# A change to a kernel

A Trainium2 kernel in raw Bass. Each change is traced through the code before it is run; then its result is given, and at the end why.

## The inputs

From the reference program:

~~~python
kernel_name = 'mk_adj_resnorm_d1_adj_256_2992c4'
_drawn_inputs = setup_inputs
def setup_inputs(seed: int = 0):
    np.random.seed(seed)
    _w = jnp.asarray
    def _rec_inputs():
        import jax
        import jax.numpy as jnp
        _gk = jax.random.key(seed)
        x = -0.000929 + 1 * jax.random.normal(jax.random.fold_in(_gk, 1), (8192, 256), jnp.float32)
        _a = jax.random.bernoulli(jax.random.fold_in(_gk, 2), 0.000976562, (8192, 8192))
        _a = jnp.logical_or(_a, jnp.swapaxes(_a, -1, -2))
        _a = jnp.logical_or(_a, jnp.eye(8192, dtype=bool))
        adj = _a.astype(jnp.int32)
        return x, adj
    x, adj = _rec_inputs()
    def _L0_gnn_setup():
        import jax, jax.numpy as jnp
        import numpy as np
        N = 4096
        IN_F = 256
        OUT_F = 64
        HEADS = 4
        NEG_SLOPE = 0.2
        key = jax.random.key(seed)
        k1, k2, k3, k4 = jax.random.split(key, 4)
        x = jax.random.normal(k1, (N, IN_F), dtype=jnp.float32)
        W = jax.random.normal(k2, (HEADS, IN_F, OUT_F), dtype=jnp.float32) * (1.0 / np.sqrt(IN_F))
        a = jax.random.normal(k3, (HEADS, 2 * OUT_F), dtype=jnp.float32) * (1.0 / np.sqrt(2 * OUT_F))
        adj_matrix = jax.random.randint(k4, (N, N), 0, 2, dtype=jnp.int32)
        return {'x': x, 'W': W, 'a': a, 'adj_matrix': adj_matrix}
    _L0_gnn_all = _L0_gnn_setup()
    _L0_gnn_in = {k: v for k, v in _L0_gnn_all.items() if k in ('W', 'a', )}
    del _L0_gnn_all
    return {
        "x": x,
        "adj": adj,
        "L0_gnn_W": _L0_gnn_in["W"],
        "L0_gnn_a": _L0_gnn_in["a"],
    }
def setup_inputs(seed=0):
    import zlib
    import numpy as np
    out = dict(_drawn_inputs(seed))
    spreads = {}
    factors = {}
    for name, (base, spread) in spreads.items():
        noise = np.random.default_rng([zlib.crc32(name.encode()), seed]).standard_normal(out[name].shape)
        drawn = base * np.exp(spread * noise) if base else spread * noise
        out[name] = jnp.asarray(drawn.astype(out[name].dtype))
    for name, factor in factors.items():
        out[name] = (out[name] * factor).astype(out[name].dtype)
    return out
~~~

## The kernel

This version passes the check below. Parts that the changes do not touch are left out, as marked.

~~~python
import concourse.bass as bass
from concourse import mybir
from contextlib import ExitStack
def gat_residual_norm(nc: bass.Bass, x: bass.AP, adj: bass.AP, W: bass.AP, a: bass.AP, out: bass.AP):
    fp32 = mybir.dt.float32
    fp16 = mybir.dt.float16
    fp8 = mybir.dt.float8e5
    fp8e4 = mybir.dt.float8e4
    u32 = mybir.dt.uint32
    i32 = mybir.dt.int32
    i8 = mybir.dt.int8
    u8 = mybir.dt.uint8
    ALU = mybir.AluOpType
    ACT = mybir.ActivationFunctionType
    AX = mybir.AxisListType
    RMAX = bass.bass_isa.ReduceOp.max
    P = 128
    N, F = x.shape
    H, _, O = W.shape
    B = 4
    T = 8
    CW = B * P
    RW = T * P
    NG = N // CW
    NC = N // RW
    NP = NC * H
    R = N // P
    KF = F // P
# ... lines 29 to 38 stand in the diff
    EPS = 1e-5
    LOW = 2.0 ** 14
    EDGE = (0x40404040, 0x04040404)
    assert N % RW == 0 and F == KF * P and H == 4 and H * O == F and NG % NB == 0
    ctx = ExitStack()
    with ctx:
        def sb(name, shape, dt):
            return ctx.enter_context(nc.sbuf_tensor(name, shape, dt))
        def sem(name):
            return ctx.enter_context(nc.semaphore(name))
        AT = sb("AT", [P, NG, B, 2, P], u32)
        raw = sb("raw", [P, 4, B, CW], i32)
        nat = sb("nat", [P, 2, CW, B], u8)
        d_all = sb("d_all", [P, R, H], fp32)
        ab = sb("ab", [P, R, H, 2], fp32)
        ident = sb("ident", [P, P], fp32)
        mx = sb("mx", [P, H], fp32)
# ... lines 56 to 65 left out
        big = sb("big", [P, 26224], fp32)
        def words(start, n):
            return big[:, start:start + n]
        sgn = words(0, 4096).bitcast(i8).rearrange("p (n b i) -> p n b i", n=NB, b=B)
        srow = words(4096, 2048).rearrange("p (n i) -> p n i", n=2)
        neg = words(6144, 4096).bitcast(fp8).rearrange("p (n b i) -> p n b i", n=NB, b=B)
        VR = 10240
        Vr = words(VR, 8320).bitcast(fp16)
        u = words(18560, 1040).rearrange("p (q v) -> p q v", v=VO)
        y = [words(start, 2048).rearrange("p (t f) -> p t f", t=T) for start in (19600, 21648)]
        XW = B * F
# ... lines 77 to 85 stand in the diff
        xg = [late[:, n * XW:(n + 1) * XW].rearrange("p (b f) -> p b f", b=B) for n in range(NX)]
        UW = B * H * VO
        U1, U2 = [[late[:, n * UW:(n + 1) * UW].rearrange("p (h b v) -> p h b v", b=B, h=H) for n in ns] for ns in ((0, 1), (2, 3))]
        acc = ctx.enter_context(nc.psum_tensor("acc", [P, 6, 512], fp32))
        tp = ctx.enter_context(nc.psum_tensor("tp", [P, 2, 512], fp32))
        s_dram = nc.dram_tensor("s_rows", [H, N], fp32, kind="Internal").ap()
        v_dram = nc.dram_tensor("v_parts", [H, NG, P, SV], fp16, kind="Internal").ap()
        w_in = sem("w_in")
        a_in = sem("a_in")
        x_in = [sem(f"x_in{n}") for n in range(NX)]
        ident_set = sem("ident_set")
        prod_done = sem("prod_done")
        wx_done = sem("wx_done")
        xTp_done = sem("xTp_done")
        xT_done = sem("xT_done")
        thin_done = sem("thin_done")
        sd_done = sem("sd_done")
        sdT_done = sem("sdT_done")
        s_kept = sem("s_kept")
        proj_done = sem("proj_done")
        mx_done = sem("mx_done")
# ... lines 107 to 112 left out
        s_out = [sem(f"s_out{n}") for n in range(NS)]
# ... lines 114 to 121 left out
        tp_done = sem("tp_done")
        at_done = sem("at_done")
# ... lines 124 to 138 left out
        added = sem("added")
# ... lines 140 to 150 left out
        adj_v = adj.rearrange("(c p t) (g w) -> c g p t w", p=P, t=B, w=CW)
        x_v = x.rearrange("(g b p) f -> g p b f", p=P, b=B)
        res_v = x.rearrange("(c t p) f -> c p t f", p=P, t=T)
        out_v = out.rearrange("(c t p) f -> c p t f", p=P, t=T)
        s_v = s_dram.rearrange("h (c w) -> h c w", w=RW)
# ... lines 156 to 158 left out
        dflat = d_all[:, :, :].rearrange("p r h -> p (r h)")
        pair = tp[:, :, :].rearrange("p n i -> p (n i)")
        def word(t, n):
            return t[:, n].rearrange("p b i -> p (b i)").bitcast(u32)
        def edges(g):
            return AT[:, g].rearrange("p b s i -> p (b s i)")
        def xt_of(n):
            return acc[:, 2 * n:2 * n + 2, :].rearrange("p k n -> p (k n)").rearrange("p (b h o) -> p h b o", b=B, h=H)
        def e_row(e, g):
            return e[:, g * B:(g + 1) * B, :].rearrange("p b h -> p h b")
        def e_of(e, g):
            return e_row(e, g).unsqueeze(3).broadcast_to([P, H, B, O])
# ... lines 171 to 175 left out
            q = t * 2 + cd
            return q // 3, (q % 3) * 2 * VO
        PIECES = ((0, 6), (6, 12), (12, 15), (15, 16))
        PART_OF_ROWS = (0, 0, 0, 1, 1, 1, 2, 2)
        def acc_piece(piece, part):
            q0, q1 = PIECES[piece]
            n = min(3, q1 - q0)
            v = acc[:, q0 // 3:(q1 + 2) // 3, 0:n * 2 * VO].rearrange("p k (s n) -> p k s n", s=n)
            return v[:, :, :, part * VO:(part + 1) * VO]
        def u_piece(piece):
# ... lines 186 to 204 stand in the diff
            return v_out[stage(g)], 16 * (g // 3 + 1)
# ... lines 206 to 217 stand in the diff
        def _(sp):
            for k in range(KF):
                sp.dma_start(Wx[:, k, 0:F].rearrange("p (h o) -> p h o", h=H),
                             W[:, k * P:(k + 1) * P, :].rearrange("h p o -> p h o")).then_inc(w_in, 16)
            sp.dma_start(aB, a.rearrange("(q h) n -> q h n", q=1).broadcast_to([P, H, 2 * O])).then_inc(a_in, 16)
            def load(c, u):
                sp.wait_ge(conv_done, c * UN + u + 1)
                sp.dma_start(raw[:, u % 4], adj_v[2 * c + u % 2, u // 2]).then_inc(raw_in[u % 4], 16)
            def load_x(g):
                sp.dma_start(xg[g % NX], x_v[g]).then_inc(x_in[g % NX], 16)
            def load_rows(c, h):
                sp.dma_start(srow[:, h % 2, :], s_v[h, c].partition_broadcast(P)).then_inc(row_in[h % 2], 16)
            def load_V(h, g):
# ... lines 231 to 243 stand in the diff
                sp.dma_start(v_dram[:, g].rearrange("h p v -> p h v"),
                             Vst[stage(g)].rearrange("p h b v -> p h (b v)")).then_inc(v_out[stage(g)], 16)
                for k in made_with(g):
                    load(0, k + 4)
                if g == 6:
                    for n in range(NS):
                        sp.wait_ge(s_out[n], 16 * NG // NS)
                    sp.wait_ge(proj_done, 6)
                    load_rows(0, 0)
                for q in range(NG):
# ... lines 254 to 261 left out
            def chunk(c, first=False, more=2):
                for h in range(H):
                    for g in range(NG):
                        s = h * NG + g
                        z = s - 2
                        if not (first and z < 0) and not (more == 0 and h == H - 1 and g >= 2):
                            sp.wait_ge(sums_done, 4 * NG * c + z + 5)
                            load_V((z // NG + 1) % H, z % NG)
                        if g == 3 and h < H - 1:
                            load_rows(c, h + 1)
                        if g == 3 and h == H - 1 and more:
                            load_rows(c + 1, 0)
                        for k in made_at(first, s):
                            ahead = (k + 4) // UN + 1
                            if ahead <= more:
                                load(c + ahead, (k + 4) % UN)
            chunk(0, first=True)
            with sp.Fori(1, NC - 2) as c:
                chunk(c)
            chunk(NC - 2, more=1)
            chunk(NC - 1, more=0)
        @block.gpsimd
        def _(pool):
            nc.gpsimd.memset(ident[:, :], 0.0).then_inc(ident_set, 1)
            pool.wait_ge(ident_set, 1)
            nc.gpsimd.affine_select(out=ident[:, :], in_=ident[:, :], compare_op=ALU.not_equal, fill=1.0,
                                    base=0, pattern=[[-1, P]], channel_multiplier=1).then_inc(ident_set, 1)
            nc.gpsimd.memset(half[:, :], -0.5).then_inc(ident_set, 1)
            pool.wait_ge(mx_done, 1)
            nc.gpsimd.partition_all_reduce(M[:, :], mx[:, :], P, RMAX).then_inc(M_done, 1)
            pool.wait_ge(scaled, 2)
            for g in range(NG):
                if g > 1:
                    pool.wait_ge(lo_done, g - 1)
                nc.gpsimd.tensor_copy(U1[g % 2][:, :, :, O], e_row(e1, g)).then_inc(ecol_done, 1)
                nc.gpsimd.tensor_copy(U2[g % 2][:, :, :, O], e_row(e2, g)).then_inc(ecol_done, 1)
            def load_res(c, n):
                pool.dma_start(y[n], res_v[c]).then_inc(res_in[n], 16)
            def deviation(c):
                pool.wait_ge(mv_done, c + 1)
                pool.sem_inc(pool_passed, 1)
                nc.gpsimd.tensor_scalar(rstd[:, :], mv[:, :, 1], EPS, None, ALU.add).then_inc(pow_done, 1)
                pool.wait_ge(pow_done, 2 * c + 1)
                nc.gpsimd.tensor_tensor(out=rstd[:, :], in0=rstd[:, :], in1=half[:, :], op=ALU.pow).then_inc(pow_done, 1)
                nc.gpsimd.tensor_scalar(shift[:, :], mv[:, :, 0], -1.0, None, ALU.mult).then_inc(shift_done, 1)
                pool.wait_ge(pow_done, 2 * c + 2)
                pool.wait_ge(shift_done, 2 * c + 1)
                nc.gpsimd.tensor_tensor(out=shift[:, :], in0=shift[:, :], in1=rstd[:, :], op=ALU.mult).then_inc(shift_done, 1)
# ... lines 310 to 319 left out
            def shares(p):
                w = ab[:, p // H * T:(p // H + 1) * T, p % H, :]
                pool.wait_ge(u_done, 3 * p + 6)
                nc.gpsimd.tensor_tensor(out=wden[:, :, :], in0=sums4()[:, :, :, O], in1=w, op=ALU.mult).then_inc(wden_done, 1)
                pool.wait_ge(wden_done, p + 1)
                nc.gpsimd.tensor_tensor(out=den[:, :], in0=wden[:, :, 0], in1=wden[:, :, 1], op=ALU.add).then_inc(den_done, 1)
                pool.wait_ge(rden_done, p + 1)
                nc.gpsimd.tensor_tensor(out=share[:, :, :], in0=w, in1=rden[:, :].unsqueeze(2).broadcast_to([P, T, 2]),
                                        op=ALU.mult).then_inc(share_done, 1)
            for c in range(NC):
                if c:
                    shares(c * H - 1)
                if c > 1:
                    store(c - 2, c % 2)
# ... lines 334 to 342 stand in the diff
            store(NC - 1, (NC - 1) % 2)
# ... lines 344 to 352 stand in the diff
                                     ACT.Copy).then_inc(at_done, 1)
            for g in range(NG):
# ... lines 355 to 367 stand in the diff
            nc.scalar.activation(e1, dM, ACT.Exp).then_inc(exp_done, 1)
            nc.scalar.activation(ab[:, :, :, 0], tN, ACT.Exp)
            nc.scalar.activation(ab[:, :, :, 1], tP, ACT.Exp).then_inc(ab_done, 1)
            def sign(g, h, b):
                r = (g * B + b) * H + h
                return nc.scalar.activation(sgn[:, g % NB, b, :], srow[:, h % 2, :], ACT.Sign,
                                            bias=dflat[:, r:r + 1], scale=-1.0)
            for g in range(NG):
                n = g % 2
                act.wait_ge(U_done, 2 * g + 2)
                act.wait_ge(ecol_done, 2 * g + 2)
                if g > 2:
                    act.wait_ge(*staged(g - 3))
# ... lines 381 to 387 stand in the diff
                    keep_first(k)
                if g in SIGNS_WITH:
                    z = SIGNS_WITH[g]
                    act.wait_ge(nd_done, 1)
                    act.wait_ge(proj_done, 4)
                    act.wait_ge(row_in[0], 16)
                    for b in range(scalar_blocks(z)):
                        ins = sign(z, 0, b)
                    ins.then_inc(sgn_done, 1)
            def low(p, part):
# ... lines 398 to 401 left out
                if isinstance(p, int) and p == 0 and part == 0:
                    act.wait_ge(*staged(NG - 2))
                if part == 0:
                    act.wait_ge(added, p + 1)
                for piece in ((0,), (1,), (2, 3))[part]:
                    ins = nc.scalar.activation(u_piece(piece), acc_piece(piece, 1), ACT.Copy, scale=1.0 / LOW)
                ins.then_inc(low_done, 1)
            def normalise(c, n, ts):
                if ts:
                    act.wait_ge(shift_done, 2 * c + 2)
# ... lines 412 to 437 stand in the diff
                chunk(2 * i, 0)
                chunk(2 * i + 1, 1)
            chunk(NC - 2, 0)
            chunk(NC - 1, 1, last=True)
            for part in range(3):
                low(NP - 1, part)
            normalise(NC - 1, (NC - 1) % 2, range(T))
        @block.vector
        def _(dve):
            dve.sem_inc(conv_done, 4)
            dve.sem_inc(sums_done, 4)
            dve.sem_inc(neg_done, 4)
            dve.sem_inc(u_done, 3)
            dve.sem_inc(added, 1)
            dve.sem_inc(at_done, 2)
# ... lines 453 to 463 stand in the diff
                nc.vector.tensor_reduce(Wx[:, :, F + n * H:F + (n + 1) * H], prod, AX.X, ALU.add).then_inc(wx_done, 1)
            def convert(k, u, plane):
                dve.wait_ge(raw_in[u % 4], 16 * (k // 4) + 16 if isinstance(k, int) else 4 * (k - u % 4) + 16)
                dve.wait_ge(tp_done, k + 1)
                dve.sem_inc(dve_passed, 1)
                to = nat[:, u % 2].rearrange("p (z w) t -> p z t w", z=2)
                of = raw[:, u % 4].rearrange("p t (z w) -> p z t w", z=2)
                if plane == 0:
# ... lines 472 to 501 stand in the diff
            nc.vector.tensor_tensor(out=tM, in0=s_all, in1=Mb, op=ALU.add).then_inc(exp_in, 1)
            dve.wait_ge(exp_in, 2)
            nc.vector.tensor_scalar(dflat, dflat, -1.0, None, ALU.mult).then_inc(nd_done, 1)
            nc.vector.tensor_scalar(tN, tM, 1.0 - SLOPE, 0.0, ALU.mult, ALU.min).then_inc(exp_in, 1)
            nc.vector.tensor_scalar(tP, tM, SLOPE - 1.0, 0.0, ALU.mult, ALU.min).then_inc(exp_in, 1)
            dve.wait_ge(exp_done, 2)
            nc.vector.tensor_scalar(e1, e1, LOW, None, ALU.mult).then_inc(scaled, 1)
            nc.vector.tensor_scalar(e2, e2, LOW, None, ALU.mult).then_inc(scaled, 1)
            dve.wait_ge(scaled, 2)
            def table(g):
# ... lines 512 to 515 left out
                nc.vector.tensor_tensor(out=U1[n][:, :, :, 0:O], in0=xt_of(n), in1=e_of(e1, g), op=ALU.mult).then_inc(U_done, 1)
                nc.vector.tensor_tensor(out=U2[n][:, :, :, 0:O], in0=xt_of(n), in1=e_of(e2, g), op=ALU.mult).then_inc(U_done, 1)
            def lows(g):
                n, z = g % 2, stage(g)
                dve.wait_ge(hi_done, 2 * g + 2)
                nc.vector.scalar_tensor_tensor(out=V_part(z, 1), in0=V_part(z, 0), scalar=-LOW, in1=rows_of(U1[n]),
                                               op0=ALU.mult, op1=ALU.add)
                nc.vector.scalar_tensor_tensor(out=V_part(z, 3), in0=V_part(z, 2), scalar=-LOW, in1=rows_of(U2[n]),
                                               op0=ALU.mult, op1=ALU.add).then_inc(lo_done, 1)
            for g in range(NG):
                table(g)
                if g:
                    lows(g - 1)
                for k in made_with(g):
                    convert(k, k, 0)
# ... lines 531 to 539 stand in the diff
                ins.then_inc(cmp_done, 1)
            def masks_of(n, g, plane, cmps, kept):
                dve.wait_ge(at_done, kept)
                dve.wait_ge(cmp_done, cmps)
                dve.wait_ge(sgn_done, n + 1)
                nc.vector.scalar_tensor_tensor(out=word(sgn, g % NB), in0=word(sgn, g % NB), scalar=EDGE[plane], in1=edges(g),
                                               op0=ALU.bitwise_and, op1=ALU.bitwise_and).then_inc(pos_done, 1)
            def rest_of(n, g, plane, kept):
                dve.wait_ge(at_done, kept)
                dve.wait_ge(sums_done, n + 1)
                dve.wait_ge(pos_done, n + 1)
                nc.vector.scalar_tensor_tensor(out=word(neg, g % NB), in0=edges(g), scalar=EDGE[plane], in1=word(sgn, g % NB),
                                               op0=ALU.bitwise_and, op1=ALU.bitwise_xor).then_inc(neg_done, 1)
            def high(p, part):
                dve.wait_ge(low_done, 3 * p + part + 1)
                for piece in ((0,), (1,), (2, 3))[part]:
                    ins = nc.vector.tensor_tensor(out=u_piece(piece), in0=u_piece(piece), in1=acc_piece(piece, 0), op=ALU.add)
                ins.then_inc(u_done, 1)
# ... lines 558 to 560 left out
            def weigh(p):
                dve.wait_ge(share_done, p + 1)
                u4 = sums4()[:, :, :, 0:O]
                nc.vector.tensor_tensor(out=u4, in0=u4, in1=share[:, :, :].unsqueeze(3).broadcast_to([P, T, 2, O]),
                                        op=ALU.mult).then_inc(wu_done, 1)
            def add_pos(p, ec, eh, n):
                dve.wait_ge(res_in[n], 8 * (ec - n) + 16)
                dve.wait_ge(wu_done, p + 1)
                yh = y[n][:, :, eh * O:(eh + 1) * O]
                nc.vector.tensor_tensor(out=yh, in0=yh, in1=sums4()[:, :, 0, 0:O], op=ALU.add).then_inc(half_added, 1)
            def add_neg(p, eh, n):
                dve.wait_ge(half_added, p + 1)
# ... lines 573 to 579 stand in the diff
                dve.wait_ge(stats_done, T * c + T)
                dve.sem_inc(dve_passed, 1)
# ... lines 582 to 588 stand in the diff
                    for g in range(NG):
                        s = h * NG + g
                        n = c * H * NG + s
# ... lines 592 to 608 stand in the diff
                            elif more:
                                convert(UN * (c + 1) + k, k, 1 - plane)
                        rest_of(n, g, plane, last[g])
                        if ended:
# ... lines 613 to 635 stand in the diff
            chunk(NC - 2, 0)
            chunk(NC - 1, 1, more=False)
            for part in range(3):
                high(NP - 1, part)
            w = ab[:, R - T:R, H - 1, :]
            dve.wait_ge(u_done, 3 * NP + 3)
            nc.vector.tensor_tensor(out=wden[:, :, :], in0=sums4()[:, :, :, O], in1=w, op=ALU.mult).then_inc(wden_done, 1)
            dve.wait_ge(wden_done, NP)
            nc.vector.tensor_tensor(out=den[:, :], in0=wden[:, :, 0], in1=wden[:, :, 1], op=ALU.add).then_inc(den_done, 1)
            inverse(NP - 1)
            dve.wait_ge(rden_done, NP)
# ... lines 647 to 649 left out
            add_pos(NP - 1, NC - 1, H - 1, 1)
            add_neg(NP - 1, H - 1, 1)
            moments(NC - 1, 1, range(T))
            spread(NC - 1)
        @block.tensor
        def _(pe):
            pe.wait_ge(ident_set, 3)
            def turn_x(g):
                n = g % 2
                pe.wait_ge(x_in[g % NX], 16 * (g // NX) + 16)
                if g > 1:
                    pe.wait_ge(xT_done, g - 1)
                for k in range(KF):
# ... lines 663 to 680 stand in the diff
                if g > 1:
                    pe.wait_ge(U_done, 2 * g - 2)
                for b in range(B):
                    for k in range(KF):
                        ins = nc.tensor.matmul(acc[:, 2 * n + b // 2, b % 2 * F:b % 2 * F + F], xT[g][:, k, b, :], Wx[:, k, 0:F],
                                               start=(k == 0), stop=(k == KF - 1))
                ins.then_inc(proj_done, 1)
            def turn_alone(k):
                pe.wait_ge(conv_done, k + 5)
                pe.wait_ge(at_done, k + 1)
                for b in range(B):
                    ins = nc.tensor.transpose(tp[:, k % 2, b * P:(b + 1) * P], natw[k % 2][:, b * P:(b + 1) * P], ident[:, :])
                ins.then_inc(tp_done, 1)
            def turn_masks(k, u):
                pe.wait_ge(conv_done, k + 5)
                pe.wait_ge(at_done, k + 2 - u % 2)
                for b in range(B):
# ... lines 698 to 714 stand in the diff
                if 0 < g < NG - 1:
                    project(g + 1)
                for k in made_with(g):
                    turn_alone(k)
            def sums(p, g):
                pe.wait_ge(pos_done, p * NG + g + 1)
                pe.wait_ge(v_in[g], 16 * p + 16)
                pe.sem_inc(pe_passed, 1)
                opened = set()
                def add(b, cd, t):
                    m = (pos, neg)[cd]
# ... lines 726 to 729 left out
                    return nc.tensor.matmul(acc[:, k, o:o + 2 * VO], m[:, g % NB, b, t * P:(t + 1) * P], Vr[:, v:v + 2 * VO],
                                            start=opens, stop=False, skip_group_check=True)
                if g in (0, NG - 1):
                    pe.wait_ge(neg_done, p * NG + g + 5)
                    pe.sem_inc(pe_passed, 1)
                    for t in range(T):
# ... lines 736 to 738 left out
                        for b in range(B):
                            for cd in range(2):
                                ins = add(b, cd, t)
                        if g == NG - 1 and t in (2, 5):
                            ins.then_inc(part_done, 1)
                else:
                    for cd in range(2):
# ... lines 746 to 748 left out
                        for b in range(B):
                            for t in range(T):
                                ins = add(b, cd, t)
                ins.then_inc(sums_done, 1)
            def one_pass(p, units):
                for g in range(NG):
                    for k, u in units(g):
                        turn_masks(k, u)
                    sums(p, g)
            for g in range(NG):
                for k in made_at(True, g):
# ... lines 760 to 768 stand in the diff
_OUTS = [((8192, 256), 'float32')]
def kernel(**inputs):
    import numpy as _np
    import concourse.bacc as _bacc
    from concourse import mybir as _mybir
    from concourse.bass_utils import run_bass_kernel_spmd as _run
    nc = _bacc.Bacc("TRN2", target_bir_lowering=False, num_devices=1)
    arrays, args = {}, []
    for name in _INS:
        a = _np.ascontiguousarray(inputs[name])
# ... lines 779 to 786 left out
~~~

## The check

Each version is built for the chip and then run in the instruction-level simulator with its race detector on. The run must end, and the outputs must be finite and agree with the reference within bounds. A version can fail by a data race, a semaphore race, a deadlock, NaN or inf, wrong values, a read of memory that it has not written, or a refusal by the build. The simulator fills memory that was never written with NaN and refuses most reads of bytes that still belong to an earlier tile. The race detector takes semaphore waits and drains, with what follows from them, as order. Queue order serves between TensorE's matmuls and transposes, except in the row-tile case below; on another engine it does not order a compute instruction's write after an earlier compute instruction's read, whatever the distance. It also counts as data races, when nothing orders them, two engines on one PSUM bank and 32-partition quadrant, reads included; two matmuls from different row tiles of one tiling mode into one bank and quadrant; and two Pool instructions in which different Q7 cores both read or both write the same 16 partitions, the cores being counted from each operand's start partition. A wait on an engine's compute instruction covers its earlier compute instructions. Most reads of SBUF or PSUM bytes last written under another tensor's name are refused, padding included.

## Change 1, to the kernel above

~~~diff
--- before.py
+++ after.py
@@ -29,10 +29,11 @@
     VO = O + 1
     HV = 4 * VO
     SV = B * HV
-    WX = F + 2 * H
+    WX = F + P // 4
+    NQ = NG // 4
     NB = 4
     NX = 4
-    NS = 4
+    NS = 2
     UN = 2 * NG
     HALF = NG // 2
     SLOPE = 0.2
@@ -77,9 +78,9 @@
         xT = [words(g * XW, XW).rearrange("p (k b q) -> p k b q", k=KF, b=B) for g in range(NG)]
         Vst = [words(start, 2080).bitcast(fp16).rearrange("p (h b v) -> p h b v", h=H, b=B) for start in (16384, 18464, 24144)]
         Wx = words(20544, KF * WX).rearrange("p (k n) -> p k n", k=KF)
-        aB = words(21072, H * 2 * O).rearrange("p (h n) -> p h n", h=H)
-        prod = words(21584, KF * F).rearrange("p (k h o) -> p k h o", k=KF, h=H)
-        sd = [words(24144 + n * CW, CW)[0:2 * H, :] for n in range(NS)]
+        aB = words(21120, H * 2 * O).rearrange("p (h n) -> p h n", h=H)
+        prod = words(21632, KF * F).rearrange("p (k h o) -> p k h o", k=KF, h=H)
+        sd = [words(24144 + n * CW, CW) for n in range(NS)]
         s_all, dM, tM, tN, tP, e2 = [words(22608 + n * R * H, R * H).rearrange("p (r h) -> p r h", h=H) for n in range(6)]
         e1 = dM
         late = AT[:, HALF:NG].rearrange("p g b s i -> p (g b s i)").bitcast(fp32)
@@ -186,19 +187,14 @@
             q0, q1 = PIECES[piece]
             n = min(3, q1 - q0)
             return u[:, q0:q1, :].rearrange("p (k s) v -> p k s v", s=n)
-        def scalar_blocks(g):
-            return B - g % 2
         def made_at(first, s):
             if not first:
                 return [s // 2] if s % 2 == 0 else []
             if s < NG:
                 return [k - UN for k in range(NG, UN) if (k - NG) * 4 // 5 == s]
             return [k for k in range(UN) if k * 3 // 2 == s - NG]
-        EARLY = 6
-        def made_early(g):
-            return [k for k in range(EARLY) if 2 * k + 4 == g]
         def made_with(g):
-            return [k for k in range(EARLY, NG) if -(-(k - EARLY) * 8 // 5) == g]
+            return [g]
         def stage(g):
             return (g + 2) % 3
         def staged(g):
@@ -206,12 +202,29 @@
         def last_x_under(q):
             return min(NG, -(-(VR + (q + 1) * SV // 2) // XW)) - 1
         SIGNS_WITH = {9: 0, 11: 1, 13: 2, 15: 3}
-        def kept_alone(first, s):
-            return made_at(True, s - 2) if first and 2 <= s < NG + 2 else []
-        def kept_pair(first, s):
+        def turned_at(first, s):
             if first:
-                return [(s - NG) // 3] if s >= NG and (s - NG) % 3 == 2 else []
-            return [s // 4] if s % 4 == 3 else []
+                return [k + i for k in made_at(True, s) for i in (-1, 0) if k % 2 == 1]
+            return [s // 2 - 1, s // 2] if s % 4 == 2 else []
+        def kept_at(first, after_first, s):
+            if first:
+                return [(s - NG) // 3 - 1] if s > NG and (s - NG) % 3 == 0 else [HALF * 2 - 1] if s == H * NG - 1 else []
+            if s == 1:
+                return [] if after_first else [-1]
+            return [(s - 5) // 4] if s % 4 == 1 else []
+        def scalar_blocks(g, last=False):
+            return B - g % 2 if not last else B if g == 0 else B - 1
+        def measured_at(s, last):
+            if last:
+                return [2 * (s - 12), 2 * (s - 12) + 1] if 12 <= s < NG else []
+            steps = (13, 15, NG + 3, NG + 5, NG + 13, NG + 15, 2 * NG + 3, 2 * NG + 5)
+            return [steps.index(s)] if s in steps else []
+        def normalised_at(s, last):
+            if last:
+                steps = (NG + 8, NG + 13, 2 * NG + 3, 2 * NG + 8, 2 * NG + 13, 3 * NG + 3, 3 * NG + 8, 3 * NG + 13)
+            else:
+                steps = (3 * NG + 3, 3 * NG + 7, 3 * NG + 11, 3 * NG + 15, 4 * NG + 3, 4 * NG + 7, 4 * NG + 11, 4 * NG + 15)
+            return [steps.index(s)] if s in steps else []
         def sums4():
             return u.rearrange("p (t c) v -> p t c v", c=2)
         @block.sync
@@ -231,13 +244,10 @@
                 sp.dma_start(Vr[:, g * SV:(g + 1) * SV], v_dram[h, g]).then_inc(v_in[g], 16)
             for g in range(NX):
                 load_x(g)
-            load(0, 0)
             for g in range(NX, NG):
                 sp.wait_ge(xTp_done, g - NX + 1)
                 load_x(g)
-                if g % 2 == 1:
-                    load(0, (g - 3) // 2)
-            for k in range(NG // 2 - 1, EARLY + 4):
+            for k in range(4):
                 load(0, k)
             for g in range(NG):
                 sp.wait_ge(lo_done, g + 1)
@@ -334,9 +344,11 @@
                     pool.wait_ge(out_done, 16 * (c - 1))
                     load_res(c, c % 2)
                 shares(c * H)
-                if c:
+                if c == NC - 1:
                     deviation(c - 1)
                 shares(c * H + 1)
+                if 0 < c < NC - 1:
+                    deviation(c - 1)
                 shares(c * H + 2)
             store(NC - 2, (NC - 2) % 2)
             deviation(NC - 1)
@@ -344,9 +356,11 @@
             pool.wait_ge(out_done, 16 * NC)
         @block.scalar
         def _(act):
-            def store_s(g):
-                act.wait_ge(sd_done, g + 1)
-                act.dma_start(s_dram[:, g * CW:(g + 1) * CW], sd[g % NS][0:H, :]).then_inc(s_out[g % NS], 16)
+            def store_s(q):
+                act.wait_ge(sd_done, q + 1)
+                for z in range(4):
+                    act.dma_start(s_dram[:, (4 * q + z) * CW:(4 * q + z + 1) * CW],
+                                  sd[q % NS][z * P // 4:z * P // 4 + H, :]).then_inc(s_out[q % NS], 16)
             def keep_first(k):
                 act.wait_ge(tp_done, k + 3)
                 nc.scalar.activation(AT[:, k // 2, :, k % 2, :].bitcast(fp32), tp[:, k % 2, :].rearrange("p (b i) -> p b i", b=B),
@@ -355,13 +369,9 @@
                 act.wait_ge(xTp_done, g + 1)
                 nc.scalar.activation(xT[g].rearrange("p k b q -> p (k b q)"),
                                      acc[:, g % 2 * 2:g % 2 * 2 + 2, :].rearrange("p k n -> p (k n)"), ACT.Copy).then_inc(xT_done, 1)
-                if g:
-                    store_s(g - 1)
-                for k in made_early(g - 2):
-                    keep_first(k)
-            store_s(NG - 1)
-            for k in made_early(NG - 2):
-                keep_first(k)
+                if g > 3 and g % 4 == 3:
+                    store_s(g // 4 - 1)
+            store_s(NQ - 1)
             act.wait_ge(exp_in, 4)
             nc.scalar.activation(e2, dM, ACT.Exp, scale=SLOPE).then_inc(exp_done, 1)
             act.wait_ge(exp_done, 1)
@@ -381,7 +391,7 @@
                 elif g == 0:
                     for z in range(NS):
                         act.wait_ge(s_out[z], 16 * NG // NS)
-                    act.wait_ge(sdT_done, NG)
+                    act.wait_ge(sdT_done, NQ)
                 nc.scalar.activation(V_part(stage(g), 0), rows_of(U1[n]), ACT.Copy, scale=1.0 / LOW).then_inc(hi_done, 1)
                 nc.scalar.activation(V_part(stage(g), 2), rows_of(U2[n]), ACT.Copy, scale=1.0 / LOW).then_inc(hi_done, 1)
                 for k in made_with(g):
@@ -412,26 +422,29 @@
                 for t in ts:
                     nc.scalar.activation(y[n][:, t, :], y[n][:, t, :], ACT.Identity, bias=shift[:, t:t + 1],
                                          scale=rstd[:, t:t + 1]).then_inc(norm_done, 1)
-            def normalised_at(h, g, last):
-                if last:
-                    return [h % 2 * 4 + g // 4] if h >= 2 and g % 4 == 3 else []
-                return [(h - 2) * 3 + g // 4 - 1] if h >= 2 and g in (5, 9, 13) else []
             def chunk(c, n, first=False, second=False, last=False):
                 for h in range(H):
                     p = c * H + h
                     act.wait_ge(row_in[h % 2], 32 * c + 16 * (h // 2 + 1))
                     for g in range(len(SIGNS_WITH) if first and h == 0 else 0, NG):
+                        if first and h == 0:
+                            for k in made_at(True, g - 4):
+                                keep_first(UN + k)
                         act.wait_ge(sums_done, p * NG + g + 1)
-                        for b in range(scalar_blocks(g)):
+                        for b in range(scalar_blocks(g, last)):
                             ins = sign(g, h, b)
-                            if b == scalar_blocks(g) - 1:
+                            if b == scalar_blocks(g, last) - 1:
                                 ins.then_inc(sgn_done, 1)
                             if g == 2 and b < 3 and not (first and h == 0):
                                 low(p - 1, b)
-                        if h == 0 and g in (5, 9) and not first and not second:
-                            normalise(c - 2, n, (6 + g // 8,))
+                        if not first and not second:
+                            normalise(c - 2, n, normalised_at(H * NG + h * NG + g, False))
                         if not first:
-                            normalise(c - 1, 1 - n, normalised_at(h, g, last))
+                            normalise(c - 1, 1 - n, normalised_at(h * NG + g, last))
+                    if first and h == 0:
+                        for z in range(NG - 4, NG):
+                            for k in made_at(True, z):
+                                keep_first(UN + k)
             chunk(0, 0, first=True)
             chunk(1, 1, second=True)
             with act.Fori(1, NC // 2 - 1) as i:
@@ -453,11 +466,12 @@
             dve.sem_inc(tp_done, 2)
             dve.wait_ge(w_in, 16 * KF)
             dve.wait_ge(a_in, 16)
+            nc.vector.memset(Wx[:, :, F + 2 * H:WX], 0.0).then_inc(wx_done, 1)
             wv = Wx[:, :, 0:F].rearrange("p k (h o) -> p k h o", h=H)
             for n in range(2):
                 for k in range(KF):
                     if n and k == 0:
-                        dve.wait_ge(wx_done, 1)
+                        dve.wait_ge(wx_done, 2)
                     nc.vector.tensor_tensor(out=prod[:, k], in0=wv[:, k], in1=aB[:, :, n * O:(n + 1) * O],
                                             op=ALU.mult).then_inc(prod_done, 1)
                 dve.wait_ge(prod_done, KF * (n + 1))
@@ -472,30 +486,30 @@
                     nc.vector.tensor_scalar(to.bitcast(fp8e4), of, 0.0, 1.0, ALU.is_gt, ALU.add, saturate=False).then_inc(conv_done, 1)
                 else:
                     nc.vector.tensor_scalar(to, of, 0.0, 59.0, ALU.is_gt, ALU.add).then_inc(conv_done, 1)
-            def keep(k):
-                dve.wait_ge(tp_done, k + 3)
-                nc.vector.tensor_scalar(AT[:, k // 2, :, k % 2, :], tp[:, k % 2, :].bitcast(u32).rearrange("p (b i) -> p b i", b=B),
-                                        EDGE[0], None, ALU.bitwise_and).then_inc(at_done, 1)
             def keep_pair(k, j, plane, n, g):
                 dve.wait_ge(tp_done, k + 4)
                 z = (g - j) % NG
                 dve.wait_ge(pos_done if z == 0 else neg_done, n + 1 if z == 0 else n - z + 5)
                 nc.vector.scalar_tensor_tensor(out=edges(j), in0=edges(j), scalar=EDGE[plane], in1=pair.bitcast(u32),
                                                op0=ALU.bitwise_and, op1=ALU.bitwise_or).then_inc(at_done, 2)
-            for g in range(NG):
-                dve.wait_ge(thin_done, g + 1)
-                if g >= NS:
-                    dve.wait_ge(s_out[g % NS], 16 * (g // NS))
-                    dve.wait_ge(sdT_done, g - NS + 1)
-                nc.vector.tensor_copy(sd[g % NS], acc[0:2 * H, 4, :]).then_inc(sd_done, 1)
-                for k in made_early(g):
-                    convert(k, k, 0)
-            thin = acc[:, 5, 0:R * 2 * H].rearrange("p (r w h) -> p r w h", w=2, h=H)
-            dve.wait_ge(sdT_done, NG)
-            nc.vector.tensor_reduce(mx[:, :], thin[:, :, 1, :].rearrange("p r h -> p h r"), AX.X, ALU.max).then_inc(mx_done, 1)
-            nc.vector.tensor_copy(s_all, thin[:, :, 0, :]).then_inc(s_kept, 1)
-            nc.vector.tensor_copy(d_all[:, :, :], thin[:, :, 1, :]).then_inc(s_kept, 1)
-            dve.wait_ge(s_kept, 2)
+            def by_nodes(q):
+                dve.wait_ge(sdT_done, q + 1)
+                of = acc[:, 5, :].rearrange("p (b z n) -> p z b n", b=B, z=4)
+                nc.vector.tensor_copy(s_all[:, q * 4 * B:(q + 1) * 4 * B, :].rearrange("p (z b) h -> p z b h", b=B),
+                                      of[:, :, :, 0:H]).then_inc(s_kept, 1)
+                nc.vector.tensor_copy(d_all[:, q * 4 * B:(q + 1) * 4 * B, :].rearrange("p (z b) h -> p z b h", b=B),
+                                      of[:, :, :, H:2 * H]).then_inc(s_kept, 1)
+            for q in range(NQ):
+                dve.wait_ge(thin_done, 4 * q + 4)
+                if q >= NS:
+                    dve.wait_ge(s_out[q % NS], 64 * (q // NS))
+                    dve.wait_ge(sdT_done, q - NS + 1)
+                nc.vector.tensor_copy(sd[q % NS], acc[:, 4, :]).then_inc(sd_done, 1)
+                if q:
+                    by_nodes(q - 1)
+            by_nodes(NQ - 1)
+            dve.wait_ge(s_kept, 2 * NQ)
+            nc.vector.tensor_reduce(mx[:, :], d_all[:, :, :].rearrange("p r h -> p h r"), AX.X, ALU.max).then_inc(mx_done, 1)
             dve.wait_ge(M_done, 1)
             Mb = M[:, :].unsqueeze(1).broadcast_to([P, R, H])
             nc.vector.tensor_tensor(out=dM, in0=d_all[:, :, :], in1=Mb, op=ALU.subtract).then_inc(exp_in, 1)
@@ -531,9 +545,9 @@
             lows(NG - 1)
             dve.wait_ge(row_in[0], 16)
             dve.wait_ge(at_done, NG + 2)
-            def compares(n, g, h):
+            def compares(n, g, h, blocks):
                 dve.wait_ge(sums_done, n + 1)
-                for b in range(scalar_blocks(g), B):
+                for b in range(blocks, B):
                     r = (g * B + b) * H + h
                     ins = nc.vector.tensor_scalar(sgnu[:, g % NB, b, :], srow[:, h % 2, :], dflat[:, r:r + 1], 255.0,
                                                   ALU.is_gt, ALU.mult)
@@ -573,7 +587,8 @@
                 yh = y[n][:, :, eh * O:(eh + 1) * O]
                 nc.vector.tensor_tensor(out=yh, in0=yh, in1=sums4()[:, :, 1, 0:O], op=ALU.add).then_inc(added, 1)
             def moments(c, n, ts):
-                dve.wait_ge(added, 4 * c + 5)
+                if ts:
+                    dve.wait_ge(added, 4 * c + 5)
                 for t in ts:
                     nc.vector.bn_stats(stats[:, t, :], y[n][:, t, :]).then_inc(stats_done, 1)
             def spread(c):
@@ -582,7 +597,7 @@
                 for t in range(T):
                     ins = nc.vector.bn_aggr(mv[:, t, :], stats[:, t, :])
                 ins.then_inc(mv_done, 1)
-            def chunk(c, plane, first=False, more=True):
+            def chunk(c, plane, first=False, after_first=False, more=True):
                 last = [UN * c + 2 * g + 4 for g in range(NG)]
                 for h in range(H):
                     dve.wait_ge(row_in[h % 2], 32 * c + 16 * (h // 2 + 1))
@@ -592,17 +607,18 @@
                         p = c * H + h - 1
                         ec, eh = (c - 1, H - 1) if h == 0 else (c, h - 1)
                         ended = not (first and h == 0)
-                        masks_of(n, g, plane, c * H * HALF + h * HALF + (g + 1) // 2, last[g])
+                        masks_of(n, g, plane, c * H * HALF + h * (HALF if more else NG - 1) + ((g + 1) // 2 if more else g), last[g])
                         if ended and g == 1:
                             high(p, 0)
                         if g < NG - 1:
-                            if scalar_blocks(g + 1) < B:
-                                compares(n + 1, g + 1, h)
-                        for k in kept_alone(first, s):
-                            keep(UN + k)
-                        for j in kept_pair(first, s) if more else []:
-                            keep_pair(UN * (c + 1) + 2 * j, j, plane, n, g)
-                            last[j] = UN * (c + 1) + 2 * j + 4
+                            if scalar_blocks(g + 1, not more) < B:
+                                compares(n + 1, g + 1, h, scalar_blocks(g + 1, not more))
+                        for j in kept_at(first, after_first, s):
+                            if j < 0:
+                                keep_pair(UN * (c + 1) + 2 * j, j + NG, 1 - plane, n, g)
+                            elif more:
+                                keep_pair(UN * (c + 1) + 2 * j, j, plane, n, g)
+                                last[j] = UN * (c + 1) + 2 * j + 4
                         for k in made_at(first, s):
                             if k < 0:
                                 convert(UN * (c + 1) + k, k + UN, plane)
@@ -613,23 +629,20 @@
                             if g == 1:
                                 high(p, 1)
                                 high(p, 2)
-                            if g == 3:
+                            if g == 5:
                                 inverse(p)
-                            if g == 4:
+                            if g == 7:
                                 weigh(p)
-                            if g == 6:
+                            if g == 9:
                                 add_pos(p, ec, eh, 1 - plane if h == 0 else plane)
-                            if g == 7:
+                            if g == 11:
                                 add_neg(p, eh, 1 - plane if h == 0 else plane)
                         if not first:
-                            if h == 0 and g in (9, 11, 13, 15):
-                                moments(c - 1, 1 - plane, (g // 2 - 4,))
-                            if h == 1 and g in (8, 10, 12, 14):
-                                moments(c - 1, 1 - plane, (g // 2,))
-                            if h == 1 and g == NG - 1:
+                            moments(c - 1, 1 - plane, measured_at(s, not more))
+                            if s == (NG + 2 if not more else 2 * NG + 13):
                                 spread(c - 1)
             chunk(0, 0, first=True)
-            chunk(1, 1)
+            chunk(1, 1, after_first=True)
             with dve.Fori(1, NC // 2 - 1) as i:
                 chunk(2 * i, 0)
                 chunk(2 * i + 1, 1)
@@ -663,18 +676,21 @@
                     for b in range(B):
                         ins = nc.tensor.transpose(acc[:, 2 * n + k, b * P:(b + 1) * P], xg[g % NX][:, b, k * P:(k + 1) * P], ident[:, :])
                 ins.then_inc(xTp_done, 1)
-            def thin(g):
-                pe.wait_ge(xT_done, g + 1)
-                pe.wait_ge(sd_done, g)
+            def thin(q):
+                pe.wait_ge(xT_done, 4 * q + 4)
+                pe.wait_ge(sd_done, q)
                 for k in range(KF):
-                    ins = nc.tensor.matmul(acc[0:2 * H, 4, :], Wx[:, k, F:WX], xT[g][:, k].rearrange("p b q -> p (b q)"),
-                                           start=(k == 0), stop=(k == KF - 1))
-                ins.then_inc(thin_done, 1)
-            def turn_sd(g):
-                pe.wait_ge(sd_done, g + 1)
+                    for z in range(4):
+                        ins = nc.tensor.matmul(acc[z * P // 4:(z + 1) * P // 4, 4, :], Wx[:, k, F:WX],
+                                               xT[4 * q + z][:, k].rearrange("p b q -> p (b q)"),
+                                               start=(k == 0), stop=(k == KF - 1))
+                        if k == KF - 1:
+                            ins.then_inc(thin_done, 1)
+            def turn_sd(q):
+                pe.wait_ge(sd_done, q + 1)
+                pe.wait_ge(s_kept, 2 * q)
                 for b in range(B):
-                    o = (g * B + b) * 2 * H
-                    ins = nc.tensor.transpose(acc[:, 5, o:o + 2 * H], sd[g % NS][:, b * P:(b + 1) * P], ident[0:2 * H, 0:2 * H])
+                    ins = nc.tensor.transpose(acc[:, 5, b * P:(b + 1) * P], sd[q % NS][:, b * P:(b + 1) * P], ident[:, :])
                 ins.then_inc(sdT_done, 1)
             def project(g):
                 n = g % 2
@@ -698,17 +714,16 @@
                     o = (2 * b + u % 2) * P
                     ins = nc.tensor.transpose(pair[:, o:o + P], natw[u % 2][:, b * P:(b + 1) * P], ident[:, :])
                 ins.then_inc(tp_done, 1)
-            turn_x(0)
-            pe.wait_ge(wx_done, 2)
             for g in range(NG):
-                if g < NG - 1:
-                    turn_x(g + 1)
-                thin(g)
-                if g:
-                    turn_sd(g - 1)
-                for k in made_early(g - 1):
-                    turn_alone(k)
-            turn_sd(NG - 1)
+                turn_x(g)
+                if g == 4:
+                    pe.wait_ge(wx_done, 3)
+                if g > 4 and g % 4 == 1:
+                    thin(g // 4 - 1)
+                if g > 4 and g % 4 == 3:
+                    turn_sd(g // 4 - 1)
+            thin(NQ - 1)
+            turn_sd(NQ - 1)
             project(0)
             project(1)
             for g in range(NG):
@@ -760,9 +775,9 @@
                     turn_alone(UN + k)
                 sums(0, g)
             for h in range(1, H):
-                one_pass(h, lambda g, h=h: [(UN + k, k) for k in made_at(True, h * NG + g)])
+                one_pass(h, lambda g, h=h: [(UN + k, k) for k in turned_at(True, h * NG + g)])
             for p in range(H, NP - H):
-                one_pass(p, lambda g: [((p + H) * HALF + g // 2, g // 2)] if g % 2 == 0 else [])
+                one_pass(p, lambda g: [((p + H) * HALF + k, k) for k in turned_at(False, g)])
             for p in range(NP - H, NP):
                 one_pass(p, lambda g: [])
 _INS = ['x', 'adj', 'L0_gnn_W', 'L0_gnn_a']
~~~

### Trace

**Step 1, inventory.**
- Constants: WX 264 to 288, new NQ=4, NS 4 to 2. `aB` and `prod` move; `sd` becomes two [128,512] tiles.
- Schedules: `made_with(g)=[g]`; new `turned_at`, `kept_at`, `measured_at`, `normalised_at`; `scalar_blocks` gains a last form.
- SP: fewer early `load`s.
- Pool: `deviation(c-1)` moves after `shares(c*H+1)`, except in the last chunk.
- ACT: `store_s` makes four DMAs; ACT keeps masks 16..31 in pass 0; normalise steps move.
- DVE: `memset` of the Wx pad, `by_nodes`, `keep` gone, new cmp_done counts, later inverse, weigh and adds, moved moments and spread.
- PE: `thin` fills bank 4 in four quadrants; `turn_sd` makes full transposes into bank 5; mask pairs turn together.

**Step 2, space.** Wx is 20544+2·288=21120, `aB` ends at 21632, `prod` at 22144, below `s_all` at 22608. `sd` ends at 25168, inside 26224. The third `Vst` lies over `sd`. ACT at g=0 closes that with `s_out[z]` ≥ 16·16/2=128 and `sdT_done` ≥ 4. Each s_out gets two stores of 64, so 128 is reached.

**Step 3, is the pad written before use?** `nc.vector.memset(Wx[:, :, F + 2 * H:WX], 0.0)` writes columns 264..287 and the reduces write 256..263. wx_done totals 3. The wait for 2 covers memset and first reduce, so overwriting `prod` is ordered. PE waits for 3 at g=4, before `thin(0)` at g=5.

**Step 4, thin in PSUM.** The output is `acc[z*32:(z+1)*32, 4, :]`, start at k=0. The four groups interleave over k in one bank. The Trainium skill (PSUM page) says the first_mm clear covers the bank only on quadrants written and that groups in different quadrants are independent. All use K=128, so only column tiles differ, and partition 96 with 32 columns is a listed start. `skip_group_check` is not given here; the group tracking is not visible, a residual risk. All 128 partitions are written before `tensor_copy(sd, acc[:, 4, :])`, which waits thin_done 4q+4, four increments per q. `thin(q)` waits sd_done q.

**Step 5, layout of by_nodes.** The transpose puts row 32z+n of block b at column 128b+32z+n, and `(b z n) -> p z b n` reads it so. The target row is 16q+4z+b = g·4+b with g=4q+z. Columns 0:4 are s and 4:8 are d, matching the two reduces. Bank 5 reuse: PE waits s_kept 2q, DVE waits sdT_done q+1. The final s_kept is 8.

**Step 6, can the prologue lock?**
- PE g=5: `thin(0)` needs xT_done 4. g=7: `turn_sd(0)` needs sd_done 1. ACT g=7 stores q=0 after its xT copy.
- PE g=9: `turn_x` needs xT_done 8, given before that store. g=11: s_kept 2 comes from DVE q=1 after sdT_done 1.
- DVE q=2 needs s_out[0] 64, stored at ACT g=7. PE g=15 `turn_sd(2)` needs s_kept 4, from DVE q=2. q=3 needs s_out[1] 64, stored at g=11.
No cycle. Reuse of a store semaphore is separated by the DVE wait, so two stores never share one in flight. `project(0)` follows `thin(3)` with xT_done 16.

**Step 7, the table loop.** `load(0,0..3)` needs conv_done ≤4, primed. SP at g issues load g+4 after conv_done g+5. DVE convert(4) needs the load from SP g=0, after lo_done 1 at DVE g=1. Turn k needs at_done k+1, keep k-2. ACT keep k at g=k needs turn k, which needs convert k. It flows to k=15, and DVE then waits at_done 18.

**Step 8, ACT keeps in pass 0.** With j=k-16, convert and turn fall at step j·4//5, keep at ACT step four later. Does turn j wait on a keep that needs later sums? Starting ACT step m needs sums(m-5); for keep j-2 that is sums(f(j-2)-1), finished when PE reaches f(j). j=6: PE g=4 needs keep j=4 at ACT g=7, which needs sums(2). Last: j=15 is turned at 12 and kept after the loop; DVE masks(15) waits at_done 34, while ACT's sign(15) needs sums(11). No cycle.
AT[8..15] also holds U1 and U2. Keep 16 follows tp_done 19, thus convert(16), thus `lows(15)` on DVE, which had waited ACT's hi_done. Both engines' reads are ordered. at_done passes from ACT to DVE only after PE saw 34, so no increments mix.

**Step 9, pairs.** Chunk 0: pair j is converted at 16+3j and 17+3j, turned at 17+3j, kept at 19+3j, pair 15 at 63. Steady: converted 4j and 4j+2, turned 4j+2, kept 4j+5, with j=15 at step 1 of the next chunk. PE's k is (p+4)·8 plus 0,1 / 2,3 / 4,5 / 6,7 at g=2,6,10,14, eight per pass. Chunk 1 skips step 1 as pair 15 was kept at 63.
Late pair: `edges & EDGE[1 - plane] | pair`; the current bit comes from the pair, since the AND clears the old one; 0x38/0x40 lack bit 0x04 and 0x3B/0x3C lack 0x40, so the pair leaves the other bit as it was. Its WAR wait: z=(1-15)%16=2, neg_done n+3, which is rest_of(n-2). With z=0 (j=9 at step 41) it waits pos_done, and `last[j]` makes rest_of wait. The last chunk runs only j=-1.

**Step 10, compare counts.** The last chunk compares g=1..15, 15 per pass, and up to g that is g: `h*(NG-1)+g` agrees. ACT signs 3 blocks then, 4 at g=0; at g=2 b still reaches 0,1,2, so all three `low` calls remain. `compares` waits sums_done n+1 before reusing the slot. SP's row load for h+1 follows a sum of pass h, past the old row's readers.

**Step 11, statistics.** The last add for c-1 is at g=11; moments start at 13, or 12 in the last chunk. Eight tiles are covered each way; spread is at 45 or 18. Pool deviation waits after `shares(4c+1)` (done by DVE step 39), or after `shares(4c)` in the last chunk, whose inverse at 21 does not depend on deviation. ACT normalises at 51.. and 3..15 of the next chunk, or 24..61. Is rstd or shift rewritten while ACT still reads it? `store(c-2)` precedes `deviation(c-1)` in Pool; its norm_done wait is in left-out lines. Pool's read of mv is covered by the later share_done wait on DVE before the next spread.

**Step 12, weighing.** No counted wait disagrees and no cycle appears. The riskiest access is the interleaved four-quadrant `thin` into bank 4, closed by the per-quadrant clear and thin_done 4q+4. Next is ACT's keep over the old U tables, closed by `act.wait_ge(tp_done, k + 3)`. The forecast is a pass, with the group check as the remaining doubt.

Verdict before the run: it passes the check (chance of passing: 80 in 100).

### Result

The version passed the check. It also gave the right result on a Trainium2 chip.

## Why change 1 passed

A near version deadlocked:

~~~text
DeadlockException: Deadlock detected!
simulate(): machine quiescent with 19 timeline(s) still parked — deadlock:
  core 0 I-1377: parked on SemWait { wait: SyncWait { sync_type: semaphore, id: 175, ant_name: Some("mv_done"), wait_mode: sem_ge_imm, wait_value: Some(1), wait_reg: None }, receive_overhead_ns: 8 }
  core 0 I-18171: parked on SemWait { wait: SyncWait { sync_type: semaphore, id: 152, ant_name: Some("conv_done"), wait_mode: sem_ge_imm, wait_value: Some(88), wait_reg: None }, receive_overhead_ns: 12 }
[cut]
~~~

From that version to this one:

~~~diff
--- before.py
+++ after.py
@@ -345,7 +345,9 @@
                     load_res(c, c % 2)
                 shares(c * H)
-                if c:
+                if c == NC - 1:
                     deviation(c - 1)
                 shares(c * H + 1)
+                if 0 < c < NC - 1:
+                    deviation(c - 1)
                 shares(c * H + 2)
             store(NC - 2, (NC - 2) % 2)
~~~

The easiest place to break is the order of Pool's `deviation(c-1)` among its `shares` calls. In a steady chunk DVE runs `spread(c-1)` at s = `2 * NG + 13` = 45. But `inverse` and `weigh` for p = 4c+1 come in pass h=2 at g=5 and g=7, steps 37 and 39, and `weigh` waits `share_done`, which only `shares(c*H+1)` raises.

The near version put `deviation(c-1)` before `shares(c*H+1)`. In chunk 1 Pool then waits for mv_done 1, raised at step 45, while DVE cannot get past 37 to 39 without Pool. The message shows mv_done parked at 1. It also shows a wait for conv_done 88 that is never met: 88 is four primed plus converts 0 to 83, and convert 83 (k=19) falls at step 38. So DVE likely stopped at 37 in `inverse`, whose body is left out. The parked wait on 88 is likely PE's `turn_masks` or SP's `load`, since both ask for that value.

The line that prevents this is `if 0 < c < NC - 1:` after `shares(c*H + 1)`. In the last chunk spread is at 18, before the inverse at 21, so deviation can stay early. It must, since ACT normalises from step 24 (the late placement there is not run). The rule, that blocking waits on two in-order streams must not cross, comes from the code and the message.

The trace in hindsight. The forecast was right. Step 11 decided it: it placed deviation after `shares(4c+1)` with that work "done by DVE step 39" and spread at 45, and checked 18 against 21 for the last chunk. It did not state that the opposite order would close a cycle, and step 12 ranked the `thin` matmuls as the riskiest access instead. The pass settles step 4's doubt about the group check. Step 11's doubt about rewriting `rstd` and `shift` rested on a left-out `norm_done` wait; no race was reported.

To carry over. When a statistics step is delayed on one engine, list the other engine's waits in its program order, and check that the work it has queued behind the wait for those statistics is not needed by the producer before they are made, separately for steady and last chunks.
